# A change to a kernel

A Trainium2 kernel in raw Bass. Each change is traced through the code before it is run; then its result is given, and at the end why.

## The inputs

From the reference program:

~~~python
kernel_name = 'mk_early_fusion_d1_tok_img256_08f12c'
~~~

The reference program's inputs, by name, type and shape:

~~~text
x: float32 [8, 1, 224, 224]
txt: float32 [8, 77, 256]
L0_tok_W: float32 [256, 49]
L0_tok_b: float32 [256]
L0_tok_pos: float32 [1, 1024, 256]
L0_attn_Wq: float32 [256, 256]
L0_attn_bq: float32 [256]
L0_attn_Wk: float32 [256, 256]
L0_attn_bk: float32 [256]
L0_attn_Wv: float32 [256, 256]
L0_attn_bv: float32 [256]
L0_attn_Wo: float32 [256, 256]
L0_attn_bo: float32 [256]
L0_ffn_Wr: float32 [256, 8]
L0_ffn_br: float32 [8]
L0_ffn_W1: float32 [8, 256, 512]
L0_ffn_b1: float32 [8, 512]
L0_ffn_W2: float32 [8, 512, 256]
L0_ffn_b2: float32 [8, 256]
L0_ffn_gamma: float32 [256]
L0_ffn_beta: float32 [256]
~~~

## The kernel

This version passes the check below. Parts that the changes do not touch are left out, as marked.

~~~python
from contextlib import ExitStack
import concourse.bass as bass
from concourse import mybir
F32 = mybir.dt.float32
F32R = mybir.dt.float32r
U32 = mybir.dt.uint32
I32 = mybir.dt.int32
ALU = mybir.AluOpType
ACT = mybir.ActivationFunctionType
AX_X = mybir.AxisListType.X
AX_XY = mybir.AxisListType.XY
P = 128
NB = 8
IMG, PATCH = 224, 7
SIDE = IMG // PATCH
NIMG = SIDE * SIDE
PD = PATCH * PATCH
NTXT = 77
S = NIMG + NTXT
D = 256
DH = D // P
NE, F = 8, 512
FQ = F // P
TOPK = 2
NT = (S + P - 1) // P
TC = 3
NC = NT // TC
# ... lines 28 to 37 left out
NIT = NIMG // P
NF = TOPK * FQ
NPG = 2 * SIDE // 4
GPI = SIDE // 4
def build(nc, x, txt, Wt, bt, pos, Wq, bq, Wk, bk, Wv, bv, Wo, bo, Wr, br, W1, b1, W2, b2, gamma, beta, out):
    with ExitStack() as ctx:
# ... lines 44 to 57 left out
        route_w = sb("route_w", [P, NB * TOPK])
        route_i = sb("route_i", [1, NB * TOPK], I32)
# ... lines 60 to 93 left out
        posb = sb("posb", [P, NIT, D], F32, ph)
        wtT = sb("wtT", [PD, D], F32, ph)
        pst = sb("pst", [PD, CW], F32, ph)
        st1 = sb("st1", [P, TC, 6], F32, ph)
        mv1 = sb("mv1", [P, TC, 2], F32, ph)
# ... lines 99 to 115 left out
        diag_w = sb("diag_w", [NB, NB, TOPK], F32, ff)
# ... lines 117 to 121 left out
        h_hi = sb("h_hi", [P, TOPK * FQ, CW], F32R, ff)
        h_lo = sb("h_lo", [P, TOPK * FQ, CW], F32R, ff)
        w1_hi = sb("w1_hi", [P, TOPK, DH, F], F32R, ff)
        w1_lo = sb("w1_lo", [P, TOPK, DH, F], F32R, ff)
        w2_hi = sb("w2_hi", [P, TOPK, FQ, D], F32R, ff)
        w2_lo = sb("w2_lo", [P, TOPK, FQ, D], F32R, ff)
        w1_raw = sb("w1_raw", [P, TOPK, DH, F], F32, ff)
        w2_raw = sb("w2_raw", [P, TOPK, FQ, D], F32, ff)
        b2_raw = sb("b2_raw", [P, TOPK, D], F32, ff)
        b1_sb = sb("b1_sb", [P, NB * TOPK * FQ], F32, ff)
        b1_cur = sb("b1_cur", [P, NF], F32, ff)
        w_cur = sb("w_cur", [P, TOPK], F32, ff)
# ... lines 134 to 137 left out
        yb = sb("yb", [P, TC, D], F32, ff)
# ... lines 139 to 142 left out
        rs3 = sb("rs3", [P, TC], F32, ff)
        ff.close()
        ps = ctx.enter_context(nc.psum_tensor("ps", [P, 8, 512], F32))
        scores = ps[:, 0:3, 0:SW]
        T0, T1, T2, AUX, OB = 3, 4, 5, 6, 7
        TB = (T0, T1, T2)
# ... lines 149 to 168 left out
        h_ready = sem("h_ready")
        h_done = sem("h_done")
        st1_done = sem("st1_done")
        mv1_done = sem("mv1_done")
# ... lines 173 to 178 left out
        xt_lo = sem("xt_lo")
        xt_copied = sem("xt_copied")
# ... lines 181 to 200 left out
        o_done = sem("o_done")
# ... lines 202 to 214 left out
        b1_in = sem("b1_in")
# ... lines 216 to 220 left out
        cur_done = sem("cur_done")
# ... lines 222 to 227 left out
        x2b_ready = sem("x2b_ready")
# ... lines 229 to 235 left out
        y_ready = sem("y_ready")
        y_done = sem("y_done")
# ... lines 238 to 243 left out
        out_ready = sem("out_ready")
# ... lines 245 to 254 left out
        def nrows(c, j):
            return LASTR if c == NC - 1 and j == TC - 1 else P
        def nxt(b, c):
            return (b + 1, 0) if c == NC - 1 else (b, c + 1)
        def wait_apart(eng, counter, value):
            eng.wait_ge(counter, value)
            eng.sem_inc(waits_apart, 1)
        def z_at(t, r):
            return Z[0:r, bass.ds(t, 1), :].rearrange("p o d -> p (o d)")
        def v_at(V, b, t, r):
            return V[0:r, bass.ds((b % 2) * NT + t, 1), :].rearrange("p o d -> p (o d)")
        def patches(b, lo=0, n=NIMG):
            first = b * NT + NIT // 2
            return Z[0:PD, bass.ds(first, NIT // 2), :].rearrange("p t d -> p (t d)")[:, lo:lo + n]
        def xT_at(X, b, h, lo, n):
            return X[:, bass.ds(b % 2, 1), h, lo:lo + n].rearrange("p o n -> p (o n)")
        def xt_psum(bank, r):
            return ps[:, bank, 0:DH * P].rearrange("p (h t) -> p h t", h=DH)[:, :, 0:r]
# ... lines 273 to 283 left out
        def _(sp):
            for g in range(2):
                sp.dma_start(img[:, g, :], x[4 * g:4 * g + 4, 0].rearrange("b (i r) w -> (b i) (r w)", r=PATCH)
                             ).then_inc(ld_img, 16)
            for w_dram, w_sb in ((Wq, wq_sb), (Wk, wk_sb), (Wv, wv_sb), (Wo, wo_sb)):
                sp.dma_start(w_sb[:], w_dram.rearrange("(h p) d -> p h d", p=P)).then_inc(ld_w, 16)
            sp.dma_start(wt_sb[:], Wt.rearrange("(h p) k -> p h k", p=P)).then_inc(ld_w, 16)
            with nc.allow_non_contiguous_dma("three bias vectors laid on partitions, once"):
                for n, b_dram in enumerate((bq, bk, bv)):
                    sp.dma_start(bcol[:, n, :], b_dram.rearrange("(h p) -> p h", p=P)).then_inc(ld_w, 16)
            sp.dma_start(bt_row[:], bt.partition_broadcast(P)).then_inc(ld_w, 16)
            sp.dma_start(v_bias[:, D:D + 1], bq[0:1].partition_broadcast(P)).then_inc(ld_w, 16)
            sp.dma_start(v_bias[:, D + 1:D + 2], bk[0:1].partition_broadcast(P)).then_inc(ld_w, 16)
            sp.dma_start(posb[:], pos[0].rearrange("(t p) d -> p t d", p=P)).then_inc(ld_w, 16)
            sp.dma_start(Z[0:NTXT, :, :].rearrange("p (b t) d -> p b t d", t=NT)[:, :, NT - 1, :],
                         txt.rearrange("b p d -> p b d")).then_inc(ld_txt, 16)
            sp.dma_start(bo_row[:], bo.partition_broadcast(P)).then_inc(ld_rows, 16)
            sp.dma_start(br_row[:], br.partition_broadcast(NB)).then_inc(ld_rows, 16)
            sp.dma_start(wr_sb[:], Wr.rearrange("(h p) e -> p h e", p=P)).then_inc(ld_rows, 16)
            sp.wait_ge(r_v, 16)
            sp.dma_start(route_i[:], top_i[:, 0:TOPK].bitcast(I32)).then_inc(r_idx, 16)
            sp.wait_ge(r_idx, 16)
            def load_experts(b):
                for k in range(TOPK):
                    e = sp.value_load(route_i[0:1, bass.ds(b * TOPK + k, 1)], min_val=0, max_val=NE - 1)
                    sp.dma_start(w1_raw[:, k], W1[bass.ds(e, 1)].rearrange("o (h p) f -> p (o h) f", p=P)
                                 ).then_inc(w1_in, 16)
                    with nc.allow_non_contiguous_dma("an expert's bias laid on partitions"):
                        sp.dma_start(b1_sb[:, bass.ds((b * TOPK + k) * FQ, FQ)],
                                     b1[bass.ds(e, 1)].rearrange("o (q p) -> p (o q)", p=P)).then_inc(b1_in, 16)
                    sp.dma_start(w2_raw[:, k], W2[bass.ds(e, 1)].rearrange("o (q p) d -> p (o q) d", p=P)
                                 ).then_inc(w2_in, 16)
                    sp.dma_start(b2_raw[:, k], b2[bass.ds(e, 1)].rearrange("o d -> (o d)").partition_broadcast(P)
                                 ).then_inc(b2_in, 16)
            sp.dma_start(gamma_row[:], gamma.partition_broadcast(P)).then_inc(ld_ffn, 16)
            sp.dma_start(beta_row[:], beta.partition_broadcast(P)).then_inc(ld_ffn, 16)
            load_experts(0)
            def store(b, c, has_next):
                if c == 0 and has_next:
                    sp.wait_ge(w1_lod, b + 1)
                    sp.wait_ge(w2_lod, b + 1)
                    sp.wait_ge(b2_done, b + 1)
                    load_experts(b + 1)
                for j in range(TC):
                    r = nrows(c, j)
                    sp.wait_ge(out_ready, b * NT + c * TC + j + 1)
                    sp.dma_start(out[bass.ds(b, 1), c * CW + j * P:c * CW + j * P + r, :].rearrange("o p d -> (o p) d"),
                                 ob[0:r, j, :]).then_inc(stored[j], 16)
            batches(sp, store)
            for j in range(TC):
                sp.wait_ge(stored[j], 16 * (1 + NB * NC))
        @block.gpsimd
        def _(pool):
            pool.memset(ones[:], 1.0).then_inc(c_zero, 1)
            pool.memset(half_neg[:], -0.5).then_inc(c_zero, 1)
            pool.memset(probs[:, S:], 0.0).then_inc(c_zero, 1)
            pool.memset(mv1[:], 0.0).then_inc(c_zero, 1)
# ... lines 341 to 348 left out
            def ln1_and_bo(b, c):
                t = b * NT + c * TC
                wait_apart(pool, mv1_done, t + TC)
                pool.tensor_scalar(ve1[:], mv1[:, :, 1], EPS, None, ALU.add).then_inc(ve1_done, 1)
                pool.wait_ge(ve1_done, b * NC + c + 1)
                pool.tensor_tensor(rs1[:], ve1[:], half_neg[:], ALU.pow).then_inc(rs1_done, 1)
                for j in range(TC):
                    r = nrows(c, j)
                    wait_apart(pool, xn_ready, t + j + 1)
                    pool.tensor_tensor(z_at(t + j, r), z_at(t + j, r), bo_row[0:r, :], ALU.add).then_inc(zb_ready, 1)
            def ln2_sum(b, c, j):
                r = nrows(c, j)
# ... lines 361 to 363 left out
                pool.tensor_scalar(ve2[0:r, j:j + 1], mv2[0:r, j, 1:2], EPS, None, ALU.add).then_inc(ve2_done, 1)
# ... lines 365 to 370 left out
                pool.tensor_copy(rstd2[0:r, bass.ds(t, 1)], rs2[0:r, j:j + 1]).then_inc(kept2, 1)
                wait_apart(pool, nmr2_done, t + 1)
                pool.tensor_copy(nmr2[0:r, bass.ds(t, 1)], nm2[0:r, j:j + 1]).then_inc(kept2, 1)
                pool.tensor_scalar(x2t[0:r, :], zs[0:r, k, :], rs2[0:r, j:j + 1], nm2[0:r, j:j + 1],
                                   ALU.mult, ALU.add).then_inc(x2_done, 1)
                wait_apart(pool, x2_done, 2 + t + 1)
                a = acc[0:r, bass.ds(b, 1), :].rearrange("p o d -> p (o d)")
                pool.tensor_tensor(a, a, x2t[0:r, :], ALU.add).then_inc(acc_done, 1)
# ... lines 379 to 382 left out
            def body(b, c, has_next):
                if has_next:
# ... lines 385 to 387 left out
                ln2_sum(b, c, 2)
            batches(pool, body)
            def add_beta(b, c):
                t = b * NT + c * TC
                for j in range(TC):
# ... lines 393 to 401 stand in the diff
            pool.wait_ge(ld_ffn, 32)
            for j in range(TC):
                pool.memset(ve3[:, j:j + 1], 1.0).then_inc(stored[j], 16)
            add_beta(0, 0)
            make_x2b(0, 0)
            def ffn(b, c, has_next):
                t = b * NT + c * TC
                more = has_next or c < NC - 1
                if more:
                    add_beta(*nxt(b, c))
                for j in range(TC):
                    r = nrows(c, j)
                    wait_apart(pool, mv3_done, t + j + 1)
                    pool.tensor_scalar(ve3[0:r, j:j + 1], mv3[0:r, j, 1:2], EPS, None, ALU.add).then_inc(ve3_done, 1)
# ... lines 416 to 428 stand in the diff
            act.wait_ge(ld_img, 32)
            act.activation(*image_views(1), ACT.Copy).then_inc(im_act, 1)
            for g in range(1, NPG, 2):
                act.wait_ge(pt_ready, g + 1)
                for dst, src in patch_views(g):
                    ins = act.activation(dst, src, ACT.Copy)
                ins.then_inc(pt_odd, 1)
            def stage_patches(b, c):
                n = width(c) - NTXT if c == NC - 1 else CW
                act.activation(pst[:, 0:n], patches(b, c * CW, n), ACT.Copy).then_inc(pst_ready, 1)
            def split_xt(b, c, j, bank):
                r = nrows(c, j)
                act.wait_ge(xt_ready, b * NT + c * TC + j + 1)
                act.activation(xs_hi[:, :, j * P:j * P + r], xt_psum(bank, r), ACT.Copy).then_inc(xt_hi, 1)
            def split_v(b, c, j):
                r = nrows(c, j)
                wait_apart(act, v_f, b * NT + c * TC + j + 1)
                act.activation(v_at(V_hi, b, c * TC + j, r), vf[0:r, j % 2, 0:D], ACT.Copy).then_inc(v_hi, 1)
            def split_g(b, c):
                w = width(c)
                for h, bank in ((0, T2), (1, AUX)):
                    act.wait_ge(g_ready, DH * (b * NC + c) + h + 1)
                    act.activation(G_hi[:, h, 0:w], ps[:, bank, 0:w], ACT.Identity, bias=g_bias[:, h:h + 1]
                                   ).then_inc(g_hi, 1)
            def exp_tile(b, c, j):
                r = nrows(c, j)
# ... lines 455 to 460 left out
            for c in range(NC):
                if c:
                    act.wait_ge(h_ready, c * TC)
                stage_patches(0, c)
                if c:
                    act.wait_ge(xt_copied, 2 * c)
                for j, bank in ((0, AUX), (1, T0), (2, T1)):
                    split_xt(0, c, j, bank)
                for j in range(TC):
                    split_v(0, c, j)
            split_g(0, 0)
            act.wait_ge(c_zero, 9)
            exp_tile(0, 0, 0)
            def body(b, c, has_next):
                t = b * NT + c * TC
                more = has_next or c < NC - 1
                if has_next:
                    wait_apart(act, h_ready, (b + 1) * NIT + c * TC)
                    stage_patches(b + 1, c)
                for j in range(TC):
                    for u in range(NC):
# ... lines 482 to 500 stand in the diff
                        split_v(b + 1, c, 1)
                        split_v(b + 1, c, 2)
            batches(act, body)
            for n, (need, dst, src, w) in enumerate(((4, 1, 0, NE), (12, 4, 3, NE), (17, 7, 6, TOPK))):
                act.wait_ge(r_v, need)
                act.activation(small[:, dst, 0:w], small[:, src, 0:w], ACT.Exp, bias=small[:, 9 + n, 0:1],
                               accum_out=small[:, 9 + n, 1:2]).then_inc(r_a, 1)
            def split_w1(b):
                act.wait_ge(w1_in, 16 * TOPK * (b + 1))
                act.activation(w1_hi[:].rearrange("p a b c -> p (a b c)"), w1_raw[:].rearrange("p a b c -> p (a b c)"),
                               ACT.Copy).then_inc(w1_hid, 1)
            def split_w2(b):
                act.wait_ge(w2_in, 16 * TOPK * (b + 1))
                for k in range(TOPK):
                    act.activation(w2_hi[:, k].rearrange("p a b -> p (a b)"), w2_raw[:, k].rearrange("p a b -> p (a b)"),
                                   ACT.Copy, scale=w_cur[:, k:k + 1]).then_inc(w2_hid, 1)
            def split_xf(b, c, h):
                w = width(c)
                act.wait_ge(xf_ready, DH * (b * NC + c) + h + 1)
                act.activation(xf_hi[:, h, 0:w], ps[:, XB, 0:w], ACT.Copy).then_inc(xf_hid, 1)
            act.wait_ge(r_v, 22)
            split_xf(0, 0, 0)
            split_xf(0, 0, 1)
            split_w1(0)
            def ffn(b, c, has_next):
# ... lines 526 to 534 stand in the diff
                    act.wait_ge(h_lod, n + f + 1)
                    act.activation(gel[:, f % 4, 0:w], ps[:, f % 4, 0:w], ACT.Gelu,
# ... lines 537 to 546 stand in the diff
        def _(dve):
            dve.wait_ge(ld_img, 32)
            dve.tensor_copy(*image_views(0)).then_inc(im_dve, 1)
            for g in range(0, NPG, 2):
                dve.wait_ge(pt_ready, g + 1)
# ... lines 552 to 581 left out
            dve.wait_ge(su_pe, 6)
            link(dve.tensor_copy(v_bias[:, 0:D], ps[:, 4, 0:D]))
            link(dve.tensor_copy(v_bias[:, D + 2:D + 3], ps[:, 4, D:D + 1]))
            link(dve.memset(v_bias[:, D + 3:VW], 0.0))
            dve.tensor_tensor(posb[:], posb[:], bt_row[:].unsqueeze(1).to_broadcast([P, NIT, D]), ALU.add
# ... lines 587 to 603 stand in the diff
                for j in range(TC):
                    r = nrows(c, j)
                    dve.tensor_scalar(xn[0:r, j, :], z_at(t + j, r), mv1[0:r, j, 0:1], rs1[0:r, j:j + 1],
                                      ALU.subtract, ALU.mult).then_inc(xn_ready, 1)
            def low_xt(b, c, j, bank):
                r = nrows(c, j)
                s = slice(j * P, j * P + r)
                dve.wait_ge(xt_hi, b * NT + c * TC + j + 1)
                dve.tensor_tensor(xs_lo[:, :, s], xt_psum(bank, r), xs_hi[:, :, s].bitcast(F32), ALU.subtract
                                  ).then_inc(xt_lo, 1)
            def copy_xT(b, c):
                n = width(c)
                dve.wait_ge(xt_lo, b * NT + c * TC + TC)
                for src, dst in ((xs_hi, xT_hi), (xs_lo, xT_lo)):
                    dve.tensor_copy(dst[:, bass.ds(b % 2, 1), :, c * CW:c * CW + n].rearrange("p o h n -> p (o h) n"),
                                    src[:, :, 0:n]).then_inc(xt_copied, 1)
            def value_sum(b, c, j, bank):
                r = nrows(c, j)
                t = b * NT + c * TC + j
                used = 3 * (t if j == 0 else t - 1)
                if type(used) is not int or used > 0:
                    dve.wait_ge(v_info, used)
                dve.wait_ge(v_ready, t + 1)
                dve.tensor_tensor(vf[0:r, j % 2, :], ps[0:r, bank, 0:VW], v_bias[0:r, :], ALU.add).then_inc(v_f, 1)
            def low_v(b, c, j):
                t = b * NT + c * TC + j
                r = nrows(c, j)
                dve.wait_ge(v_hi, t + 1)
                dve.tensor_tensor(v_at(V_lo, b, c * TC + j, r), vf[0:r, j % 2, 0:D], v_at(V_hi, b, c * TC + j, r).bitcast(F32),
                                  ALU.subtract).then_inc(v_lo, 1)
                qz = q_zero[0:r, j % 2:j % 2 + 1]
                dve.tensor_scalar(qz, vf[0:r, j % 2, D:D + 1], 0.0, None, ALU.not_equal).then_inc(v_info, 1)
                dve.tensor_copy(c_row[0:r, bass.ds(t, 1)], vf[0:r, j % 2, D + 2:D + 3]).then_inc(v_info, 1)
                dve.wait_ge(v_info, 3 * t + 2)
                dve.tensor_scalar(mask[0:r, bass.ds(t, 1)], vf[0:r, j % 2, D + 1:D + 2], 0.0, qz, ALU.not_equal, ALU.mult
                                  ).then_inc(v_info, 1)
            def low_g(b, c):
                w = width(c)
                for h, bank in ((0, T2), (1, AUX)):
                    dve.wait_ge(g_hi, DH * (b * NC + c) + h + 1)
                    dve.scalar_tensor_tensor(out=G_lo[:, h, 0:w], in0=ps[:, bank, 0:w], scalar=g_bias[:, h:h + 1],
                                             in1=G_hi[:, h, 0:w].bitcast(F32), op0=ALU.add, op1=ALU.subtract
                                             ).then_inc(g_lo, 1)
            def shift(b, c, j):
                t = b * NT + c * TC + j
                r = nrows(c, j)
                cr = c_row[0:r, bass.ds(t, 1)]
                dve.wait_ge(v_info, 3 * (t + 1))
                dve.wait_ge(s_ready, t + 1)
                dve.reduce_max(smax[0:r, j, 0:1], scores[0:r], AX_XY).then_inc(max_done, 1)
                dve.wait_ge(max_done, t + 1)
                dve.tensor_tensor(smax[0:r, j, 1:2], smax[0:r, j, 0:1], cr, ALU.add).then_inc(full_max, 1)
# ... lines 656 to 669 stand in the diff
                dve.wait_ge(x2_done, 2 + t - (T > 0))
                dve.wait_ge(o_ready, t + 1)
                dve.scalar_tensor_tensor(out=zs[0:r, T % 2, :], in0=ps[0:r, OB, 0:D], scalar=smax[0:r, j, 5:6],
                                         in1=z_at(t, r), op0=ALU.mult, op1=ALU.add).then_inc(o_done, 1)
                dve.wait_ge(o_done, t + 1)
                dve.bn_stats(st2[0:r, j, :], zs[0:r, T % 2, :]).then_inc(st2_done, 1)
                dve.tensor_copy(z_at(t, r), zs[0:r, T % 2, :]).then_inc(z_back, 1)
# ... lines 677 to 684 stand in the diff
                copy_xT(0, c)
                value_sum(0, c, 0, T2)
                value_sum(0, c, 1, AUX)
                low_v(0, c, 0)
                value_sum(0, c, 2, T0)
                low_v(0, c, 1)
                low_v(0, c, 2)
            low_g(0, 0)
            shift(0, 0, 0)
            def body(b, c, has_next):
# ... lines 695 to 732 stand in the diff
                rstep[0] += 1
                ins.then_inc(r_v, 1)
                dve.wait_ge(r_v, rstep[0])
            sm = lambda i: small[:, i, :]
            dve.wait_ge(r_pe, 1)
# ... lines 738 to 740 left out
            rlink(dve.tensor_tensor(sm(0), ps[0:NB, 1, 0:NE], br_row[:], ALU.add))
# ... lines 742 to 761 left out
            rlink(dve.tensor_scalar(small[:, 14, 0:TOPK], small[:, 7, 0:TOPK], small[:, 11, 3:4], None, ALU.mult))
            for k in range(TOPK):
                rlink(dve.tensor_scalar(diag_w[:, :, k], ident[0:NB, 0:NB], small[:, 14, k:k + 1], None, ALU.mult))
            dve.wait_ge(r_pe, 4)
            rlink(dve.tensor_copy(route_w[:], ps[:, 3, 0:NB * TOPK]))
            def low_w1(b):
                dve.wait_ge(w1_hid, b + 1)
# ... lines 769 to 774 stand in the diff
                    v = "p a b -> p (a b)"
                    ins = dve.scalar_tensor_tensor(
                        out=w2_lo[:, k].rearrange(v), in0=w2_raw[:, k].rearrange(v),
                        scalar=route_w[:, bass.ds(b * TOPK + k, 1)], in1=w2_hi[:, k].rearrange(v).bitcast(F32),
                        op0=ALU.mult, op1=ALU.subtract)
                ins.then_inc(w2_lod, 1)
            def sum_b2(b):
                dve.wait_ge(b2_in, 16 * TOPK * (b + 1))
                dve.tensor_scalar(b2_sum[:], b2_raw[:, 0, :], route_w[:, bass.ds(b * TOPK, 1)], None, ALU.mult
                                  ).then_inc(b2_half, 1)
                dve.wait_ge(b2_half, b + 1)
                dve.scalar_tensor_tensor(out=b2_sum[:], in0=b2_raw[:, 1, :], scalar=route_w[:, bass.ds(b * TOPK + 1, 1)],
                                         in1=b2_sum[:], op0=ALU.mult, op1=ALU.add).then_inc(b2_done, 1)
            def low_xf(b, c, h):
                w = width(c)
                dve.wait_ge(xf_hid, DH * (b * NC + c) + h + 1)
                dve.tensor_tensor(xf_lo[:, h, 0:w], ps[:, XB, 0:w], xf_hi[:, h, 0:w].bitcast(F32), ALU.subtract
                                  ).then_inc(xf_lod, 1)
            def ln3(b, c, j):
                t = b * NT + c * TC + j
                r = nrows(c, j)
                dve.wait_ge(x2b_ready, t + 1)
                dve.wait_ge(y_ready, t + 1)
                dve.tensor_tensor(yb[0:r, j, :], ps[0:r, Y0 + j, 0:D], x2b[0:r, j, :], ALU.add).then_inc(y_done, 1)
                dve.wait_ge(y_done, TC + t + 1)
                dve.bn_stats(st3[0:r, j, :], yb[0:r, j, :]).then_inc(st3_done, 1)
                wait_apart(dve, st3_done, t + 1)
                dve.bn_aggr(mv3[0:r, j, :], st3[0:r, j, :]).then_inc(mv3_done, 1)
            def norm3(b, c, j):
                t = b * NT + c * TC + j
                r = nrows(c, j)
                dve.wait_ge(rs3_done, t + 1)
                dve.tensor_scalar(yb[0:r, j, :], yb[0:r, j, :], mv3[0:r, j, 0:1], rs3[0:r, j:j + 1],
                                  ALU.subtract, ALU.mult).then_inc(nrm_done, 1)
                dve.wait_ge(nrm_done, t + 1)
                dve.tensor_tensor(yb[0:r, j, :], yb[0:r, j, :], gamma_row[0:r, :], ALU.mult).then_inc(gam_done, 1)
# ... lines 811 to 817 stand in the diff
            for j in range(TC):
                dve.tensor_scalar(x2s[:, j, :], z_at(j, P), rstd2[:, j:j + 1], nmr2[:, j:j + 1], ALU.mult, ALU.add
                                  ).then_inc(x2s_ready, 1)
            dve.wait_ge(ld_ffn, 32)
# ... lines 822 to 827 stand in the diff
            def ffn(b, c, has_next):
                n = NF * (b * NC + c)
                w = width(c)
                more = has_next or c < NC - 1
                for f in range(NF + 1):
                    if f < NF:
                        dve.wait_ge(gelu_done, n + f + 1)
                        dve.tensor_copy(h_hi[:, f, 0:w], gel[:, f % 4, 0:w]).then_inc(h_hid, 1)
                    if f:
                        g = f - 1
                        dve.wait_ge(h_hid, n + g + 1)
                        dve.tensor_tensor(h_lo[:, g, 0:w], gel[:, g % 4, 0:w], h_hi[:, g, 0:w].bitcast(F32),
# ... lines 840 to 853 stand in the diff
                ln3(b, c, 1)
                norm3(b, c, 0)
                ln3(b, c, 2)
                norm3(b, c, 1)
                norm3(b, c, 2)
            batches(dve, ffn)
        @block.tensor
        def _(pe):
# ... lines 862 to 880 left out
            for hd in range(DH):
                for he in range(DH):
                    m = pe.matmul(ps[:, 6, hd * D:(hd + 1) * D], wq_sb[:, he, hd * P:(hd + 1) * P], wk_sb[:, he, :],
# ... lines 884 to 886 left out
            for hd in range(DH):
                for he in range(DH):
                    m = pe.matmul(ps[:, 7, hd * D:(hd + 1) * D], wv_sb[:, he, hd * P:(hd + 1) * P], woT[:, he, :],
# ... lines 890 to 892 left out
            for hd in range(DH):
                d = slice(hd * P, (hd + 1) * P)
                pe.matmul(ps[:, 5, hd * 4:hd * 4 + 1], wq_sb[:, 0, d], ident[:, 0:1], start=True, stop=True)
                pe.matmul(ps[:, 5, hd * 4 + 1:hd * 4 + 2], wk_sb[:, 0, d], ident[:, 0:1], start=True, stop=True)
                for he in range(DH):
                    pe.matmul(ps[:, 5, hd * 4 + 2:hd * 4 + 3], wq_sb[:, he, d], bcol[:, 1, he:he + 1],
                              start=(he == 0), stop=(he == DH - 1))
                for he in range(DH):
                    m = pe.matmul(ps[:, 5, 16 + hd:17 + hd], wk_sb[:, he, d], bcol[:, 0, he:he + 1],
# ... lines 902 to 918 left out
            def embed(c, j, bank):
                m = pe.matmul(ps[:, bank, 0:D], pst[:, j * P:(j + 1) * P], wtT[:], start=True, stop=True)
                m.then_inc(h_ready, 1)
            def turn_xn(b, c, j, bank):
                r = nrows(c, j)
                pe.wait_ge(xn_ready, b * NT + c * TC + j + 1)
                for h in range(DH):
                    m = pe.transpose(ps[:, bank, h * P:h * P + r], xn[0:r, j, h * P:(h + 1) * P], ident[0:r, 0:r])
                m.then_inc(xt_ready, 1)
            def values(b, c, j, bank):
                r = nrows(c, j)
                pe.wait_ge(xt_lo, b * NT + c * TC + j + 1)
# ... lines 931 to 940 stand in the diff
                r = nrows(c, j)
                pe.wait_ge(g_lo, DH * (b * NC + c + 1))
                if c == 0 and j == 0:
                    pe.wait_ge(xt_copied, 2 * NC * (b + 1))
                s = slice(j * P, j * P + r)
# ... lines 946 to 949 left out
            def turn_probs(b, c, j, before):
                t = b * NT + c * TC + j
                r = nrows(c, j)
# ... lines 953 to 957 left out
                        kt = u * TC + k
                        m = pe.transpose(ps[:, TB[u], k * P:k * P + r], probs[0:r, kt * P:(kt + 1) * P], ident[0:r, 0:r])
                    m.then_inc(t_ready, 1)
            def attend(b, c, j):
                t = b * NT + c * TC + j
# ... lines 963 to 968 stand in the diff
                    for kt in range(u * TC, (u + 1) * TC):
                        kr = LASTR if kt == NT - 1 else P
                        for PT, V in ((PT_hi, V_hi), (PT_hi, V_lo), (PT_lo, V_hi)):
                            m = pe.matmul(ps[0:r, OB, 0:D], PT[0:kr, kt, 0:r], v_at(V, b, kt, kr),
                                          start=(n == 0), stop=(n == 3 * NT - 1))
                            n += 1
                m.then_inc(o_ready, 1)
            for c in range(NC):
# ... lines 977 to 979 left out
                for j, bank in ((0, AUX), (1, T0), (2, T1)):
                    if c * TC + j < NIT:
                        embed(c, j, bank)
                for j, bank in ((0, AUX), (1, T0), (2, T1)):
                    turn_xn(0, c, j, bank)
                for j, bank in ((0, T2), (1, AUX), (2, T0)):
                    if j:
                        pe.wait_ge(xt_lo, c * TC + j)
                    values(0, c, j, bank)
            pe.wait_ge(v_f, NT)
            queries(0, 0)
            scores_of(0, 0, 0)
            def body(b, c, has_next):
                t = b * NT + c * TC
                more = has_next or c < NC - 1
                pn = (b + 1) * NT + c * TC if has_next else NB * NT
                hn = (b + 1) * NIT + c * TC
                m = b * NC + c
                bn, cn = nxt(b, c)
                turn_probs(b, c, 0, [[(v_f, pn - 1)], [(v_f, pn)], []])
                scores_of(b, c, 1)
                if has_next:
                    pe.wait_ge(pst_ready, (b + 1) * NC + c + 1)
                    embed(c, 0, AUX)
                    pe.wait_ge(t_lo, NC * t + 1)
                    embed(c, 1, T0)
                    if c < NC - 1:
# ... lines 1007 to 1026 stand in the diff
                    values(b + 1, c, 0, AUX)
                turn_probs(b, c, 2, [[(xt_lo, pn + 2)], [(xt_lo, pn + 3)], [(g_lo, DH * (m + 1) + 1)]]
                           if has_next else [[], [], [(g_lo, DH * (m + 1) + 1)] if more else []])
                if more:
                    scores_of(bn, cn, 0)
                if has_next:
                    pe.wait_ge(t_lo, NC * (t + 2) + 1)
                    values(b + 1, c, 1, T0)
                    pe.wait_ge(t_lo, NC * (t + 2) + 2)
                    values(b + 1, c, 2, T1)
# ... lines 1037 to 1051 left out
            pe.matmul(ps[:, 3, 0:NB * TOPK], ones[0:NB, :], diag_w[:].rearrange("p b k -> p (b k)"),
                      start=True, stop=True).then_inc(r_pe, 1)
            def turn_x2(b, c, h):
                m = b * NC + c
                pe.wait_ge(x2s_ready, TC * (m + 1))
                for j in range(TC):
                    r = nrows(c, j)
# ... lines 1059 to 1063 left out
            def ffn(b, c, has_next):
                m = b * NC + c
                n = NF * m
                t = b * NT + c * TC
                w = width(c) + width(c) % 2
                more = has_next or c < NC - 1
# ... lines 1070 to 1072 left out
                for f in range(NF):
# ... lines 1074 to 1079 left out
                if more:
                    turn_x2(*nxt(b, c), 0)
                if c == 0:
                    pe.wait_ge(w2_lod, b + 1)
                for j in range(TC):
                    r = nrows(c, j)
                    pe.wait_ge(y_done, t + j + 1)
                    i = 0
                    for f in range(NF):
# ... lines 1089 to 1091 left out
                        for H, W in ((h_hi, w2_hi), (h_hi, w2_lo), (h_lo, w2_hi)):
                            ins = pe.matmul(ps[0:r, Y0 + j, 0:D], H[:, f, j * P:j * P + r], W[:, k, q, :],
                                            start=(i == 0), stop=(i == 3 * NF - 1))
                            i += 1
                    ins.then_inc(y_ready, 1)
                    if j == 0 and more:
                        pe.wait_ge(xf_lod, DH * (m + 1) + 1)
                        turn_x2(*nxt(b, c), 1)
# ... lines 1100 to 1117 left out
~~~

## The check

Each version is built for the chip and then run in the instruction-level simulator with its race detector on. The run must end, and the outputs must be finite and agree with the reference within bounds. A version can fail by a data race, a semaphore race, a deadlock, NaN or inf, wrong values, a read of memory that it has not written, or a refusal by the build. The simulator fills memory that was never written with NaN and refuses most reads of bytes that still belong to an earlier tile. The race detector takes semaphore waits and drains, with what follows from them, as order. Queue order serves between TensorE's matmuls and transposes, except in the row-tile case below; on another engine it does not order a compute instruction's write after an earlier compute instruction's read, whatever the distance. It also counts as data races, when nothing orders them, two engines on one PSUM bank and 32-partition quadrant, reads included; two matmuls from different row tiles of one tiling mode into one bank and quadrant; and two Pool instructions in which different Q7 cores both read or both write the same 16 partitions, the cores being counted from each operand's start partition. A wait on an engine's compute instruction covers its earlier compute instructions. Most reads of SBUF or PSUM bytes last written under another tensor's name are refused, padding included.

## Change 1, to the kernel above

~~~diff
--- before.py
+++ after.py
@@ -393,9 +393,9 @@
                     r = nrows(c, j)
                     wait_apart(pool, x2s_ready, t + j + 1)
                     pool.tensor_tensor(z_at(t + j, r), z_at(t + j, r), beta_row[0:r, :], ALU.add).then_inc(zbeta, 1)
-            def make_x2b(b, c):
+            def make_x2b(b, c, tiles=range(TC)):
                 wait_apart(pool, b2_done, b + 1)
-                for j in range(TC):
+                for j in tiles:
                     r = nrows(c, j)
                     pool.tensor_tensor(x2b[0:r, j, :], x2s[0:r, j, :], b2_sum[0:r, :], ALU.add
                                        ).then_inc(x2b_ready, 1)
@@ -416,13 +416,13 @@
                     pool.wait_ge(ve3_done, t + j + 1)
                     pool.tensor_tensor(rs3[0:r, j:j + 1], ve3[0:r, j:j + 1], half_neg[0:r, 0:1], ALU.pow
                                        ).then_inc(rs3_done, 1)
+                    if more:
+                        make_x2b(*nxt(b, c), [j])
                 for j in range(TC):
                     r = nrows(c, j)
                     pool.wait_ge(gam_done, t + j + 1)
                     wait_apart(pool, stored[j], 16 * (b * NC + c + 1))
                     pool.tensor_tensor(ob[0:r, j, :], yb[0:r, j, :], z_at(t + j, r), ALU.add).then_inc(out_ready, 1)
-                if more:
-                    make_x2b(*nxt(b, c))
             batches(pool, ffn)
         @block.scalar
         def _(act):
@@ -482,19 +482,19 @@
                         act.wait_ge(t_ready, NC * (t + j) + u + 1)
                         act.activation(PT_hi[:, TC * u:TC * (u + 1), :].rearrange("p a b -> p (a b)"),
                                        ps[:, TB[u], 0:CW], ACT.Copy).then_inc(t_hi, 1)
+                    if j == 1:
+                        if has_next:
+                            act.wait_ge(xt_copied, 2 * ((b + 1) * NC + c))
+                            split_xt(b + 1, c, 0, AUX)
+                            split_xt(b + 1, c, 1, T0)
+                            split_xt(b + 1, c, 2, T1)
+                        if more:
+                            split_g(*nxt(b, c))
                     if j < TC - 1:
                         exp_tile(b, c, j + 1)
                     elif more:
                         exp_tile(*nxt(b, c), 0)
-                    if j == 0 and has_next:
-                        act.wait_ge(xt_copied, 2 * ((b + 1) * NC + c))
-                        split_xt(b + 1, c, 0, AUX)
                     if j == 1:
-                        if has_next:
-                            split_xt(b + 1, c, 1, T0)
-                            split_xt(b + 1, c, 2, T1)
-                        if more:
-                            split_g(*nxt(b, c))
                         if has_next:
                             split_v(b + 1, c, 0)
                     if j == 2 and has_next:
@@ -526,9 +526,6 @@
                 n = NF * (b * NC + c)
                 w = width(c)
                 if c == 0:
-                    wait_apart(act, b1_in, 16 * TOPK * (b + 1))
-                    act.activation(b1_cur[:], b1_sb[:, bass.ds(b * NF, NF)], ACT.Copy).then_inc(cur_done, 1)
-                    act.activation(w_cur[:], route_w[:, bass.ds(b * TOPK, TOPK)], ACT.Copy).then_inc(cur_done, 1)
                     act.wait_ge(cur_done, 2 * (b + 1))
                 for f in range(NF):
                     act.wait_ge(f_ready, n + f + 1)
@@ -537,10 +534,11 @@
                                    bias=b1_cur[:, f:f + 1]).then_inc(gelu_done, 1)
                     if c == 0 and f == 1:
                         split_w2(b)
+                if has_next or c < NC - 1:
+                    split_xf(*nxt(b, c), 0)
                 if c == NC - 1 and has_next:
                     split_w1(b + 1)
                 if has_next or c < NC - 1:
-                    split_xf(*nxt(b, c), 0)
                     split_xf(*nxt(b, c), 1)
             batches(act, ffn)
         @block.vector
@@ -587,17 +585,23 @@
                               ).then_inc(su_done, 1)
             dve.wait_ge(su_done, 1)
             dve.wait_ge(ld_txt, 16)
-            def tokens(b, c, j, bank):
-                t = b * NT + c * TC + j
-                r = nrows(c, j)
-                T = c * TC + j
-                if T < NIT:
-                    dve.wait_ge(h_ready, b * NIT + T + 1)
-                    dve.tensor_tensor(z_at(t, P), ps[:, bank, 0:D], posb[:, T, :], ALU.add).then_inc(h_done, 1)
-                    wait_apart(dve, h_done, b * NIT + T + 1)
-                dve.bn_stats(st1[0:r, j, :], z_at(t, r)).then_inc(st1_done, 1)
-                wait_apart(dve, st1_done, t + 1)
-                dve.bn_aggr(mv1[0:r, j, :], st1[0:r, j, :]).then_inc(mv1_done, 1)
+            def tokens(b, c):
+                t = b * NT + c * TC
+                for j, bank in ((0, AUX), (1, T0), (2, T1)):
+                    T = c * TC + j
+                    if T < NIT:
+                        dve.wait_ge(h_ready, b * NIT + T + 1)
+                        dve.tensor_tensor(z_at(t + j, P), ps[:, bank, 0:D], posb[:, T, :], ALU.add).then_inc(h_done, 1)
+                for j in range(TC):
+                    T = c * TC + j
+                    r = nrows(c, j)
+                    if T < NIT:
+                        wait_apart(dve, h_done, b * NIT + T + 1)
+                    dve.bn_stats(st1[0:r, j, :], z_at(t + j, r)).then_inc(st1_done, 1)
+                for j in range(TC):
+                    r = nrows(c, j)
+                    wait_apart(dve, st1_done, t + j + 1)
+                    dve.bn_aggr(mv1[0:r, j, :], st1[0:r, j, :]).then_inc(mv1_done, 1)
             def normal1(b, c):
                 t = b * NT + c * TC
                 dve.wait_ge(rs1_done, b * NC + c + 1)
@@ -656,14 +660,20 @@
                 dve.wait_ge(full_max, t + 1)
                 dve.tensor_scalar(smax[0:r, j, 2:3], cr, smax[0:r, j, 1:2], SCALE, ALU.subtract, ALU.mult
                                   ).then_inc(shift_done, 1)
-            def finish(b, c, j):
+            def invert_sum(b, c, j):
                 t = b * NT + c * TC + j
                 r = nrows(c, j)
                 dve.wait_ge(exp_done, t + 1)
                 dve.reciprocal(smax[0:r, j, 4:5], smax[0:r, j, 3:4]).then_inc(rinv_done, 1)
+            def mask_sum(b, c, j):
+                t = b * NT + c * TC + j
+                r = nrows(c, j)
                 dve.wait_ge(rinv_done, t + 1)
                 dve.tensor_tensor(smax[0:r, j, 5:6], mask[0:r, bass.ds(t, 1)], smax[0:r, j, 4:5], ALU.mult
                                   ).then_inc(rs_done, 1)
+            def finish(b, c, j):
+                t = b * NT + c * TC + j
+                r = nrows(c, j)
                 dve.wait_ge(rs_done, t + 1)
                 dve.wait_ge(zb_ready, t + 1)
                 T = c * TC + j
@@ -677,8 +687,7 @@
                 wait_apart(dve, st2_done, t + 1)
                 dve.bn_aggr(mv2[0:r, j, :], st2[0:r, j, :]).then_inc(mv2_done, 1)
             for c in range(NC):
-                for j, bank in ((0, AUX), (1, T0), (2, T1)):
-                    tokens(0, c, j, bank)
+                tokens(0, c)
                 normal1(0, c)
                 for j, bank in ((0, AUX), (1, T0), (2, T1)):
                     low_xt(0, c, j, bank)
@@ -695,38 +704,44 @@
                 t = b * NT + c * TC
                 more = has_next or c < NC - 1
                 for j in range(TC):
+                    invert_sum(b, c, j)
                     for u in range(NC):
                         dve.wait_ge(t_hi, NC * (t + j) + u + 1)
                         s = slice(TC * u, TC * (u + 1))
                         dve.tensor_tensor(PT_lo[:, s, :].rearrange("p a b -> p (a b)"), ps[:, TB[u], 0:CW],
                                           PT_hi[:, s, :].rearrange("p a b -> p (a b)").bitcast(F32), ALU.subtract
                                           ).then_inc(t_lo, 1)
-                    if j < TC - 1:
-                        shift(b, c, j + 1)
-                    elif more:
-                        shift(*nxt(b, c), 0)
-                    if j == 0 and has_next:
-                        for i, bank in ((0, AUX), (1, T0), (2, T1)):
-                            tokens(b + 1, c, i, bank)
-                        normal1(b + 1, c)
+                    mask_sum(b, c, j)
+                    if j == 0:
+                        shift(b, c, 1)
+                        if has_next:
+                            tokens(b + 1, c)
                     if j == 1:
+                        if has_next:
+                            normal1(b + 1, c)
+                        finish(b, c, 0)
+                        if has_next:
+                            low_xt(b + 1, c, 0, AUX)
+                        shift(b, c, 2)
+                        if more:
+                            low_g(*nxt(b, c))
                         if has_next:
                             low_xt(b + 1, c, 1, T0)
                             low_xt(b + 1, c, 2, T1)
                             copy_xT(b + 1, c)
+                        finish(b, c, 1)
+                        if has_next:
+                            value_sum(b + 1, c, 0, AUX)
+                            low_v(b + 1, c, 0)
+                    if j == 2:
                         if more:
-                            low_g(*nxt(b, c))
-                    if j == 2 and has_next:
-                        value_sum(b + 1, c, 1, T0)
-                        value_sum(b + 1, c, 2, T1)
-                        low_v(b + 1, c, 1)
-                        low_v(b + 1, c, 2)
-                    finish(b, c, j)
-                    if j == 0 and has_next:
-                        low_xt(b + 1, c, 0, AUX)
-                    if j == 1 and has_next:
-                        value_sum(b + 1, c, 0, AUX)
-                        low_v(b + 1, c, 0)
+                            shift(*nxt(b, c), 0)
+                        if has_next:
+                            value_sum(b + 1, c, 1, T0)
+                            value_sum(b + 1, c, 2, T1)
+                            low_v(b + 1, c, 1)
+                            low_v(b + 1, c, 2)
+                        finish(b, c, 2)
             batches(dve, body)
             rstep = [0]
             def rlink(ins):
@@ -769,6 +784,10 @@
                 v = "p a b c -> p (a b c)"
                 dve.tensor_tensor(w1_lo[:].rearrange(v), w1_raw[:].rearrange(v), w1_hi[:].rearrange(v).bitcast(F32),
                                   ALU.subtract).then_inc(w1_lod, 1)
+            def take_cur(b):
+                dve.wait_ge(b1_in, 16 * TOPK * (b + 1))
+                dve.tensor_copy(b1_cur[:], b1_sb[:, bass.ds(b * NF, NF)]).then_inc(cur_done, 1)
+                dve.tensor_copy(w_cur[:], route_w[:, bass.ds(b * TOPK, TOPK)]).then_inc(cur_done, 1)
             def low_w2(b):
                 for k in range(TOPK):
                     dve.wait_ge(w2_hid, TOPK * b + k + 1)
@@ -811,7 +830,7 @@
             def make_x2s(b, c, j):
                 t = b * NT + c * TC + j
                 r = nrows(c, j)
-                dve.wait_ge(x2b_ready, b * NT + c * TC)
+                dve.wait_ge(x2b_ready, b * NT + (c - 1) * TC + j + 1)
                 dve.tensor_scalar(x2s[0:r, j, :], z_at(t, r), rstd2[0:r, bass.ds(t, 1)], nmr2[0:r, bass.ds(t, 1)],
                                   ALU.mult, ALU.add).then_inc(x2s_ready, 1)
             dve.wait_ge(kept2, 2 * NB * NT)
@@ -822,6 +841,7 @@
             sum_b2(0)
             low_xf(0, 0, 0)
             low_xf(0, 0, 1)
+            take_cur(0)
             low_w1(0)
             dve.memset(st3[:, 0, :], 0.0).then_inc(h_lod, 4)
             dve.memset(st3[:, 1, :], 0.0).then_inc(y_done, TC)
@@ -840,14 +860,15 @@
                                           ALU.subtract).then_inc(h_lod, 1)
                     if c == 0 and f == 2:
                         low_w2(b)
-                    if more and 3 <= f < 3 + TC:
-                        make_x2s(*nxt(b, c), f - 3)
+                    if more and 1 <= f < 1 + TC:
+                        make_x2s(*nxt(b, c), f - 1)
+                if more:
+                    low_xf(*nxt(b, c), 0)
                 if c == NC - 1 and has_next:
+                    take_cur(b + 1)
                     low_w1(b + 1)
                     dve.wait_ge(x2b_ready, NT * (b + 1))
                     sum_b2(b + 1)
-                if more:
-                    low_xf(*nxt(b, c), 0)
                 ln3(b, c, 0)
                 if more:
                     low_xf(*nxt(b, c), 1)
@@ -931,10 +952,13 @@
                 s = slice(j * P, j * P + r)
                 three(ps[0:r, bank, 0:VW], [[X[:, h, s] for h in range(DH)] for X in (xs_hi, xs_lo)],
                       [[W[:, h, :] for h in range(DH)] for W in (WV_hi, WV_lo)]).then_inc(v_ready, 1)
-            def queries(b, c):
+            def queries(b, c, second=()):
                 w = width(c) + width(c) % 2
                 pe.wait_ge(xt_copied, 2 * (b * NC + c + 1))
                 for hd, bank in ((0, T2), (1, AUX)):
+                    if hd:
+                        for s, v in second:
+                            pe.wait_ge(s, v)
                     three(ps[:, bank, 0:w], [[A[:, h, hd * P:(hd + 1) * P] for h in range(DH)] for A in (A_hi, A_lo)],
                           [[xT_at(X, b, h, c * CW, w) for h in range(DH)] for X in (xT_hi, xT_lo)]).then_inc(g_ready, 1)
             def scores_of(b, c, j):
@@ -963,6 +987,8 @@
                 r = nrows(c, j)
                 if c == 0 and j == 0:
                     pe.wait_ge(v_lo, NT * (b + 1))
+                if type(t) is not int or t:
+                    pe.wait_ge(o_done, t)
                 n = 0
                 for u in range(NC):
                     pe.wait_ge(t_lo, NC * t + u + 1)
@@ -1007,20 +1033,19 @@
                         pe.wait_ge(t_lo, NC * t + 2)
                         embed(c, 2, T1)
                 attend(b, c, 0)
-                if has_next:
-                    turn_xn(b + 1, c, 0, AUX)
                 nh = min(TC, NIT - c * TC)
                 turn_probs(b, c, 1, [[(h_done, hn + 2)], [(h_done, hn + nh)], []] if has_next else [[], [], []])
                 scores_of(b, c, 2)
                 if has_next:
+                    pe.wait_ge(h_done, hn + 1)
+                    turn_xn(b + 1, c, 0, AUX)
                     pe.wait_ge(t_lo, NC * (t + 1) + 1)
                     turn_xn(b + 1, c, 1, T0)
                     pe.wait_ge(t_lo, NC * (t + 1) + 2)
                     turn_xn(b + 1, c, 2, T1)
-                    pe.wait_ge(xt_lo, pn + 1)
                 if more:
                     pe.wait_ge(t_lo, NC * (t + 1) + 3)
-                    queries(bn, cn)
+                    queries(bn, cn, [(xt_lo, pn + 1)] if has_next else [])
                 attend(b, c, 1)
                 if has_next:
                     pe.wait_ge(g_lo, DH * (m + 2))
~~~

### Trace

1. Hunks in diff order.
 - Pool `make_x2b`: gains a `tiles` argument.
 - Pool `ffn`: makes the next chunk's x2b inside the rs3 loop, before the `ob` adds; the call after those adds goes (x2b, x2s, b2_sum, `x2b_ready`).
 - ACT `ffn`: loses the `b1_cur`/`w_cur` copies; `split_xf(nxt, 0)` precedes `split_w1`.
 - DVE `tokens`: split into three loops (Z, st1, mv1).
 - DVE `finish`: split into `invert_sum`, `mask_sum`, `finish` (smax, OB).
 - DVE body: reordered, with `finish` 0 later.
 - DVE `take_cur`: new, increments `cur_done`.
 - `make_x2s`: waits a per-tile `x2b_ready` and runs at f = 1..3; `low_xf(nxt, 0)` moves earlier.
 - PE: `queries` waits before AUX, `attend` waits `o_done`, `turn_xn` 0 moves after `scores_of(b, c, 2)`.

2. Does the attention reordering deadlock? Take b=0, c=0, t=0, pn=9, hn=8.
 - PE runs turn_probs 0, scores 1, embeds, attend 0 (its `o_done` wait is for 0, met at once), then turn_probs 1, which waits `h_done` 9+1=10 and 8+3=11.
 - DVE at j=0 runs `shift(b, c, 1)` on `s_ready` 2, then `tokens`, giving `h_done` 11. Both are issued without anything from turn_probs 1.
 - DVE at j=1 needs turn_probs 1, then `normal1`. PE's `turn_xn` 0 now stands behind turn_probs 1, so `xn_ready` 10 can arrive.
 - ACT takes `split_xt` 0, 1, 2. DVE runs `finish(0)` on `o_ready` 1, then `low_xt` 0 gives `xt_lo` 10.
 - PE `queries` writes T2 after `t_lo` 6 and AUX after `xt_lo` 10. `split_g`, `low_g` and `exp_tile` 2 follow.
 - attend 1 waits `o_done` 1, given by `finish(0)`. No cycle appears.

3. Does `queries(nxt)` need the copy that DVE issues after `low_g`? For c=0 it is (0,1), wanting `xt_copied` 2*2=4, met in the prologue. For c=2 it is (1,0), wanting 2*(3+1)=8, and `copy_xT(1,0)` ran in body (0,0). It closes there.

4. PSUM and G buffers. `split_g` overwrites G_hi while `scores_of(b, c, 2)` may read it: `g_ready` comes from later matmuls, and TensorE matmuls complete in program order, so that wait covers the scores. OB is rewritten only after `pe.wait_ge(o_done, t)`: attend at t=1 wants 1, at t=2 wants 2 (`finish(1)`, in DVE's j=1 block), and the next chunk's attend 0 wants 3 (`finish(2)`). T0 and T1 for turn_probs 2 still wait `xt_lo` pn+2 and pn+3.

5. Vector state. `smax[:, 0, 5]` is written at j=0 and read by `finish(0)` at j=1. Its next writer is the next chunk's `mask_sum`, behind `dve.wait_ge(o_done, t + 1)`. mv1 is read by `normal1`; `low_xt` then waits `xt_hi`, which follows `xt_ready` and `xn_ready`, before the next `tokens`. st1 reads end before `rs1_done`. For zs, `x2_done` 1+t means tile t-2 is finished on Pool. Pool lines 385 to 387 are left out, so their exact order is not checked.

6. `take_cur`. Two copies give `cur_done` 2(b+1), the value ACT waits. DVE rewrites `b1_cur` for b+1 after the f loop of c=2, which waited `gelu_done` n+8, so the last bias reads are over. `w_cur` was read by `split_w2` at c=0, earlier in ACT's queue. `load_experts(b+1)` sits behind `w1_lod` b+1, which DVE issues after `take_cur(b)`. SBUF fp32 copies are legal on VectorE.

7. `make_x2s` thresholds. For next (0,1) the value is 0+0+j+1 = 1, 2, 3: the Pool reads of x2s[j] for chunk 0. For next (1,0) it is 9-3+j+1 = 7, 8, 9: chunk 2 of batch 0. PE's reads of x2s ended before `xf_hid`, which `low_xf(·, 1)` waited. The x2s tiles are protected.

8. Pool's `make_x2b(nxt, [j])`. The x2b[j] write follows `mv3_done` t+j+1, so `ln3(j)` has read x2b[j]. Its x2s input is covered by `add_beta`'s `x2s_ready` waits. At c=2, `b2_done` b+2 comes from `sum_b2(b + 1)`, which DVE issues before `ln3(b, c, 0)`. x2b itself is safe.

9. What else did the removed placement order? Formerly the x2b writes stood after all three `ob` adds. Those read `yb[0:r, j, :]`:
 `pool.tensor_tensor(ob[0:r, j, :], yb[0:r, j, :], z_at(t + j, r), ALU.add).then_inc(out_ready, 1)`.
 The next writer of yb[j] is DVE's `ln3` of the next chunk:
 `dve.wait_ge(x2b_ready, t + 1)`, `dve.wait_ge(y_ready, t + 1)`, then `dve.tensor_tensor(yb[0:r, j, :], ...)`.
 yb is `[P, TC, D]`, one slot per j and no second buffer.
 With chunk (0,0), then (0,1), `ln3(0,1,0)` waits `x2b_ready` 4. Before the change, Pool's fourth increment followed the `ob` adds of chunk 0. Now it follows only rs3 for j=0, and `gam_done` and `stored` waits still lie between Pool and the `ob` adds.

10. Does another path cover that read? DVE's waits in `ffn(0,1)` before `ln3(0,1,0)`:
 - `gelu_done`, from ACT, which waits `f_ready` and `h_lod`;
 - `h_hid`, its own;
 - `make_x2s` of (0,2), at `x2b_ready` 4, 5, 6, all issued before Pool's `ob` adds of chunk 0;
 - `xf_hid`, from ACT through PE and `x2s_ready`, a DVE count;
 - `y_ready`, from PE, whose printed waits are `y_done`, `w2_lod`, `xf_lod`, `x2s_ready`.
 `out_ready` is waited by SP only, and `stored` by Pool and SP. Expert loads do not close it at c=1. `rs3_done` of chunk 1 is first waited in `norm3(0,1,0)`, after `ln3(0,1,0)` and `ln3(0,1,1)` have been issued. So yb[2] is ordered, while yb[0] and yb[1] are not. PE lines 1070 to 1079 and 1089 to 1091 are left out; the printed lines give no wait on Pool.

11. Weighing. The attention half holds, its riskiest access being OB, closed by the `o_done` wait. In the FFN, DVE's write of yb[0] for chunk 1 and Pool's `ob` read of yb[0] for chunk 0 are left unordered. The missing order does not depend on timing, since the detector accepts only waits and drains between engines. Values may well come out right, as Pool is probably early, and no hang is seen. The forecast is a data race on yb, first between chunks (0,0) and (0,1).

Verdict before the run: it fails with a data race (chance of passing: 5 in 100).

### Result

The version failed with a data race.

~~~text
RaceCondition: Single-core race (core 0)
WRITE(yb) without proper synchronization with prior op READ(yb) which is Pool instruction #662, but this WRITE is only synchronized with Pool instructions through #661.
Prior Instruction I-964 :  PL TensorTensor out=[dt.float32@ob_set:[[768, 128], [1, 256]]] in=[dt.float32@yb_set:[[768, 128], [1, 256]], dt.float32@Z_set:R[Pool_tmp_969][[18432, 128], [1, 256]]] op=AluOpType.add  update:S[out_ready]++1
Current Instruction I-4005 : DVE TensorTensor wait:S[y_ready]>=R[DVE_tmp_3787] out=[dt.float32@yb_set:[[768, 128], [1, 256]]] in=[dt.float32@ps_set+2560:[[4096, 128], [1, 256]], dt.float32@x2b_set:[[768, 128], [1, 256]]] op=AluOpType.add  update:S[y_done]++1
~~~

## Trying a fix

Steps 9 and 10 found this fault. The message's I-4005 is `ln3` writing yb slot 0, offset 0, and Pool #662 (I-964) is the `ob` add still reading it; DVE is synchronized only through #661. `ln3` needs `out_ready` at the previous chunk's total, t at j=0.

~~~diff
--- before.py
+++ after.py
@@ -813,4 +813,6 @@
                 t = b * NT + c * TC + j
                 r = nrows(c, j)
+                if j == 0 and (type(t) is not int or t):
+                    dve.wait_ge(out_ready, t)
                 dve.wait_ge(x2b_ready, t + 1)
                 dve.wait_ge(y_ready, t + 1)
~~~

At j=0, t equals all `ob` adds of earlier chunks, so one wait covers the three yb slots; it is 3 at chunk (0,1) and never negative. Those adds need `gam_done`, which DVE issued in the previous chunk, and older stores, so no cycle appears. Later `out_ready` increments need this chunk's `gam_done`, behind the wait. The early `make_x2b` stays. The remaining risk is a second fault later in the FFN half or in left-out lines; a pass is likely. Chance of passing: 87 in 100.

The patched version passed the check.

The run confirms that waiting on `out_ready` at j=0 closes the race with no deadlock; the patched version was not run on a chip. The patch cures the fault but orders more than needed: `ln3` of tile 0 waits for all three `ob` adds, giving up its overlap with those of tiles 1 and 2. The early `make_x2b` stays. The change's other hunks passed together and were not tested singly.

## Why change 1 failed

The deciding rule comes from the check: only waits and drains, with what follows from them, order one engine's write after another engine's earlier read.

In the passing kernel `make_x2b(*nxt(b, c))` stood after the three `ob` adds, so `dve.wait_ge(x2b_ready, t + 1)` in `ln3` also covered Pool's reads of `yb`.

A chip is exposed too: the Trainium skill's architecture overview calls unsynchronised access to the same memory by independent engines a real hazard, and a Pool held by the `stored[j]` wait could read the next chunk's `yb` (not run).

The trace in hindsight. Steps 9 and 10 decided it, and they hold.

A slip, in step 2: "waits `h_done` 9+1=10" should be hn + 2 = 8 + 2 = 10; the value stands and nothing hangs on it.

Step 10's remark that yb[2] is ordered follows from the `rs3_done` wait in `norm3(0,1,0)`. Steps 5 and 10 left Pool and PE lines unseen; the failing run settles step 10's doubt for tile 0. That run shows no race for tile 1, since it stopped at tile 0, and the patched version orders both. The registers leave the loop trip unnamed, so the chunk pair (0,0) and (0,1) remains likely, not shown.

To carry over. When a producer that signals a semaphore is moved ahead of other work on its engine, list every wait on that semaphore and check which reads and writes in that other work, here the reads of `yb`, those waits were also covering.
